# A change to a kernel

A Trainium2 kernel in Tile for eight cores. Each change is traced through the code before it is run; then its result is given, and at the end why.

## The inputs

From the reference program:

~~~python
kernel_name = 'mk_seq_preln_d2_jaxref_r8_714adf'
~~~

The reference program's inputs, by name, type and shape, before any split over the cores:

~~~text
L0_attn_x: bfloat16 [8, 512, 128]
L0_attn_w_in: bfloat16 [128, 128]
L0_attn_log_lambda: bfloat16 [128]
L0_attn_w_out: bfloat16 [128, 128]
L0_attn_D_skip: bfloat16 [128]
L0_attn_ln1_g: bfloat16 [128]
L0_attn_ln1_b: bfloat16 [128]
L0_attn_ln2_g: bfloat16 [128]
L0_attn_ln2_b: bfloat16 [128]
L0_attn_w1: bfloat16 [256, 128]
L0_attn_b1: bfloat16 [256]
L0_attn_w2: bfloat16 [128, 256]
L0_attn_b2: bfloat16 [128]
L0_ffn_router_w: bfloat16 [8, 128]
L0_ffn_w1: bfloat16 [8, 256, 128]
L0_ffn_w2: bfloat16 [8, 128, 256]
L1_attn_Wq: bfloat16 [128, 128]
L1_attn_Wk: bfloat16 [128, 128]
L1_attn_Wv: bfloat16 [128, 128]
L1_attn_Wo: bfloat16 [128, 128]
L1_ffn_gate_w: bfloat16 [128, 8]
L1_ffn_bias: bfloat16 [8]
L1_ffn_up_w: bfloat16 [8, 128, 512]
L1_ffn_up_b: bfloat16 [8, 512]
L1_ffn_down_w: bfloat16 [8, 512, 128]
L1_ffn_down_b: bfloat16 [8, 128]
L1_ffn_sw_up: bfloat16 [128, 512]
L1_ffn_sb_up: bfloat16 [512]
L1_ffn_sw_down: bfloat16 [512, 128]
L1_ffn_sb_down: bfloat16 [128]
~~~

## The kernel

This version passes the check below. Parts that the changes do not touch are left out, as marked.

~~~python
import concourse.bass as bass
from concourse import mybir
from concourse.replica_groups import get_cc_xor_peer_info
F32 = mybir.dt.float32
BF = mybir.dt.bfloat16
I32 = mybir.dt.int32
U32 = mybir.dt.uint32
AF = mybir.ActivationFunctionType
OP = mybir.AluOpType
AX = mybir.AxisListType
PSUM = bass.MemoryType.PSUM
EPS = 1e-5
LNEXP = "natural_log_exp_and_others"
GELU = "gelu_and_others"
def input_shard_spec():
    return {"L0_attn_x": (("core_a", "core_b", "hbm"), None, None)}
def kernel(tc, ins, outs):
    body(tc, ins, outs)
def body(tc, ins, outs):
    nc = tc.nc
    out = outs[0]
    ENG = mybir.EngineType
# ... lines 23 to 26 left out
    T = 512
    NT = 4
    with (
        tc.tile_pool(name="const", bufs=1) as cp,
        tc.tile_pool(name="act", bufs=1) as ap,
        tc.tile_pool(name="work", bufs=2) as wp,
    ):
        x_nat = cp.tile([128, NT, 128], BF, name="x_nat")
        wa = cp.tile([128, 6, 128], BF, name="wa")
        fw1T = cp.tile([128, 1, 2048], BF, name="fw1T")
        fw2T = cp.tile([128, 2, 1024], BF, name="fw2T")
        upw = cp.tile([128, 9, 512], BF, name="upw")
        dww = cp.tile([128, 9, 4, 128], BF, name="dww")
# ... lines 40 to 44 left out
        wq4 = cp.tile([128, 4, 128], BF, name="wq4")
# ... lines 46 to 50 left out
        ubc = cp.tile([128, 9, 512], BF, name="ubc")
# ... lines 52 to 56 left out
        vca = cp.tile([128, 4], BF, name="vca")
        vcb = cp.tile([128, 4], BF, name="vcb")
        def col(eng, tl, i, nme, w=1):
            eng.dma_start(tl[:, i:i + w], ins[nme][:].rearrange("(w d) -> d w", w=w), allow_slow_non_contiguous=True)
# ... lines 61 to 63 left out
        eps1 = cp.tile([128, 1], F32, name="eps1")
        nc.vector.memset(eps1[:], EPS)
        eps2 = cp.tile([128, 1], F32, name="eps2")
        nc.vector.memset(eps2[:], EPS * EPS / (1 + EPS))
        pri = cp.tile([1, 8], F32, name="pri")
        for e in range(8):
            nc.vector.memset(pri[:, e:e + 1], e / 16)
        wz = cp.tile([128, 128], BF, name="wz")
        nc.vector.memset(wz[:], 0.0)
        ident = cp.tile([128, 128], BF, name="ident")
# ... lines 74 to 79 left out
        lmn = cp.tile([128, 2], F32, name="lmn")
        nc.gpsimd.tensor_scalar(lmn[:, 0:1], vca[:, 2:3], 0.0, None, OP.min)
        nc.gpsimd.tensor_scalar(lmn[:, 1:2], vca[:, 2:3], -1.0, 0.0, OP.mult, OP.min)
        col(nc.gpsimd, vcb, 2, "L0_attn_b1", 2)
        b2r = cp.tile([1, 128], BF, name="b2r")
        nc.gpsimd.dma_start(b2r[:], ins["L0_attn_b2"][:].rearrange("(o d) -> o d", o=1))
        ones = cp.tile([1, 128], BF, name="ones")
        nc.vector.memset(ones[:], 1.0)
        vrow = cp.tile([8, 128], BF, name="vrow")
        nc.gpsimd.dma_start(vrow[:], ins["L0_ffn_router_w"][:])
        gw = cp.tile([128, 8], BF, name="gw")
        nc.gpsimd.dma_start(gw[:], ins["L1_ffn_gate_w"][:])
        gwb = cp.tile([128, 8], BF, name="gwb")
        nc.gpsimd.dma_start(gwb[:], ins["L1_ffn_gate_w"][:][0:1, :].to_broadcast([128, 8]))
        gbias = cp.tile([1, 8], BF, name="gbias")
        nc.gpsimd.dma_start(gbias[:], ins["L1_ffn_bias"][:].rearrange("(o d) -> o d", o=1))
        dbias = cp.tile([9, 128], BF, name="dbias")
        nc.gpsimd.dma_start(dbias[0:8, :], ins["L1_ffn_down_b"][:])
        nc.gpsimd.dma_start(dbias[8:9, :], ins["L1_ffn_sb_down"][:].rearrange("(o d) -> o d", o=1))
        cmask = cp.tile([128, 128], BF, name="cmask")
        nc.gpsimd.memset(cmask[:], 0.0)
        nc.gpsimd.affine_select(cmask[:], cmask[:], [[-1, 128]], OP.is_ge, -1e30, base=0, channel_multiplier=1)
        VA = ap.tile([128, NT, 16, 9], BF, name="VA")
        nc.gpsimd.memset(VA[:], 1.0)
        gm = cp.tile([128, 4], BF, name="gm")
# ... lines 105 to 107 left out
        sel = cp.tile([128, 8, 128], BF, name="sel")
        nc.gpsimd.memset(sel[:], 0.0)
        nc.gpsimd.affine_select(sel[:], sel[:], [[-1, 8], [0, 128]], OP.not_equal, 1.0, base=0, channel_multiplier=1)
        nTs = [cp.tile([128, 128], BF, name="nT%d" % a) for a in range(2)]
        for nT in nTs:
            nc.gpsimd.memset(nT[:], 0.0)
        nhalf = cp.tile([128, 1], F32, name="nhalf")
        nc.gpsimd.memset(nhalf[:], -0.5)
        vc = cp.tile([128, 8], F32, name="vc")
        g1, b1l, lgl, Dsk, g2 = (vc[:, i:i + 1] for i in range(5))
        def stats(srcs, nme):
            n = len(srcs)
            st = wp.tile([128, n, 6], F32, name="st_" + nme)
            mv = wp.tile([128, n, 2], F32, name="mv_" + nme)
            for i, s in enumerate(srcs):
                nc.vector.bn_stats(st[:, i, :], s)
                nc.vector.bn_aggr(mv[:, i, :], st[:, i, :])
            return mv
        def rstd(mv, n, nme, eps=None):
            r = wp.tile([128, n], F32, name="r_" + nme)
            nc.scalar.activation(r[:], mv[:, :, 1], AF.Ln, bias=(eps or eps1)[:])
            nc.scalar.activation(r[:], r[:], AF.Exp, scale=-0.5)
            return r
        def norm(dst, src, mv, r, i, eng=None):
            (eng or nc.vector).tensor_scalar(dst, src, mv[:, i, 0:1], r[:, i:i + 1], OP.subtract, OP.mult)
        rwT = cp.tile([128, 8], BF, name="rwT")
        wqT = cp.tile([128, 4, 128], BF, name="wqT")
        wkm = cp.tile([128, 4, 128], BF, name="wkm")
        nc.gpsimd.memset(wkm[:], 0.0)
        z1T = ap.tile([128, T], BF, name="z1T")
        acc = ap.tile([128, NT, 128], F32, name="acc")
        waT = cp.tile([128, 6, 128], BF, name="waT")
        with tc.tile_pool(name="psA", bufs=1, space=PSUM) as pa:
            def pt(shape=None, dt=F32):
                return pa.tile(shape or [128, 512], dt, name="pa", tag="pa", bufs=4)
            wt2 = pa.tile([128, 1024], BF, name="wt2")
            wmt = pa.tile([128, 512], F32, name="wm")
            def fl(n):
                for _ in range(n):
                    nc.tensor.matmul(wmt[:, 0:128], wz[:], wz[:], start=True, stop=True, skip_group_check=True)
            H = (0, 1)
            zr = ap.tile([128, NT, 128], BF, name="zr")
            z0 = ap.tile([128, NT, 128], BF, name="z0")
            st0 = wp.tile([128, NT, 6], F32, name="st0")
            mv0 = wp.tile([128, NT, 2], F32, name="mv0")
            r2 = wp.tile([128, NT], F32, name="r2")
            r1 = wp.tile([128, NT], F32, name="r1")
            g1p = cp.tile([128, 1], F32, name="g1p")
            dgD = cp.tile([128, 128], BF, name="dgD")
            nmr = cp.tile([128, NT], F32, name="nmr")
            lsum = cp.tile([128, 1], F32, name="lsum")
            lam2 = cp.tile([128, 2], F32, name="lam2")
            woT = cp.tile([128, 128], BF, name="woT")
            w1g = cp.tile([128, 2, 128], BF, name="w1g")
            b1p = cp.tile([128, 2], F32, name="b1p")
# ... lines 163 to 178 left out
            nc.vector.tensor_copy(vc[:, 0:4], vca[:])
            nc.vector.tensor_scalar(g1p[:], vca[:, 0:1], float((1 + EPS) ** -0.5), None, OP.mult)
            nc.vector.tensor_add(lsum[:], lmn[:, 0:1], lmn[:, 1:2])
            zps = []
# ... lines 183 to 186 left out
            for h in H:
                zp = pt([128, 1024], BF)
                for i in range(2):
# ... lines 190 to 193 left out
                    if t == 1:
                        nc.vector.tensor_scalar(lam2[:], lmn[:], lsum[:], None, OP.mult)
                    nc.tensor.transpose(zp[:, i * 128:(i + 1) * 128], zr[:, t, :], ident[:])
                    fl(1)
                zps.append(zp)
            nc.vector.tensor_copy(waT[:, 0, :], wt1[:, 0:128])
            nc.vector.scalar_tensor_tensor(nmr[:], mv0[:, :, 0], -1.0, r1[:], OP.mult, OP.mult)
            nc.vector.tensor_scalar(woT[:], wt1[:, 128:256], lam2[:, 1:2], None, OP.mult)
            nc.vector.tensor_scalar(dgD[:], ident[:], Dsk, None, OP.mult)
            us = []
            for h in H:
                u = ap.tile([128, 256], BF, name="u%d" % h)
                nc.scalar.activation(u[:], zps[h][:, 0:256], AF.Identity, bias=b1l, scale=g1p[:])
                us.append(u)
            hps = [pa.tile([128, 4, 128], F32, name="hp", tag="hp", bufs=2) for _ in H]
            ys = []
            prev = 0.0
            for h in H:
                up = pt()
                nc.tensor.matmul(up[:, 0:256], waT[:, 0, :], us[h][:], start=True, stop=True)
                y = ap.tile([128, 256], BF, name="ys%d" % h)
                nc.vector.tensor_tensor_scan(y[:], lam2[:, 0:1].to_broadcast([128, 256]), up[:, 0:256], prev, OP.mult, OP.add)
                prev = y[:, 255:256]
                ys.append(y)
# ... lines 218 to 227 left out
            mvh = [wp.tile([128, 2, 2], F32, name="mvh%d" % h) for h in H]
            sth = [wp.tile([128, 2, 6], F32, name="sth%d" % h) for h in H]
            rh = [wp.tile([128, 2], F32, name="rh%d" % h) for h in H]
# ... lines 231 to 254 left out
            nc.vector.tensor_copy(vc[:, 4:8], vcb[:])
            nc.vector.tensor_scalar(w1g[:], waT[:, 2:4, :], g2, None, OP.mult)
            for j in range(4):
                nc.gpsimd.tensor_copy(wkm[:, j, :].rearrange("p (g j d) -> p g j d", g=4, j=4)[:, :, j, :],
# ... lines 259 to 262 left out
            for h in H:
                h2 = ap.tile([128, 2, 128], BF, name="h2%d" % h)
# ... lines 265 to 271 left out
                h2T = ap.tile([128, 256], BF, name="h2T%d" % h)
# ... lines 273 to 275 left out
            for h in H:
                hid = [ap.tile([128, 256], BF, name="hid%d%d" % (h, c)) for c in range(2)]
                for c in range(2):
                    hm = pt()
                    nc.tensor.matmul(hm[:, 0:256], w1g[:, c, :], h2Ts[h][:], start=True, stop=True)
                    if c == 0:
                        nc.vector.tensor_scalar(hid[c][:], hm[:, 0:256], b1p[:, 0:1], 0.0, OP.add, OP.max)
                    else:
                        nc.scalar.activation(hid[c][:], hm[:, 0:256], AF.Relu, bias=b1p[:, 1:2])
# ... lines 285 to 287 left out
            for h in H:
# ... lines 289 to 291 left out
                stz = wp.tile([128, 2, 6], F32, name="stz%d" % h)
                mv = wp.tile([128, 2, 2], F32, name="mvz%d" % h)
                for i in range(2):
                    nc.vector.bn_stats(stz[:, i, :], hps[h][:, i, :])
                for i in range(2):
                    nc.vector.bn_aggr(mv[:, i, :], stz[:, i, :])
                mvz.append(mv)
                rz.append(rstd(mv, 2, "z%d" % h))
            nc.scalar.preload_act_table_set(GELU)
            fl(24)
            zqs = [pt([128, 1024], BF) for _ in H]
            for h in H:
                z1 = ap.tile([128, 2, 128], BF, name="z1%d" % h)
# ... lines 305 to 310 left out
            for h in H:
                nc.vector.tensor_copy(acc[:, 2 * h:2 * h + 2, :], hps[h][:, 0:2, :])
        mc.__exit__(None, None, None)
        mc = tc.manual_schedule(engines={ENG.Pool})
        mc.__enter__()
        mvs = []
        def stats_mv(h, nme):
            return (wp.tile([128, 2, 6], F32, name="st_%s%d" % (nme, h)), wp.tile([128, 2, 2], F32, name="mv_%s%d" % (nme, h)))
        with tc.tile_pool(name="psB", bufs=1, space=PSUM, reuse_waits="tile") as pb:
            def p2():
                return pb.tile([128, 2, 512], F32, name="p2", tag="p2", bufs=3)
            def p1(dt=F32):
                return pb.tile([128, 512] if dt == F32 else [128, 1024], dt, name="p1", tag="p1", bufs=2)
            hps, yps = [], {}
            def b_up(e):
                hp = p2()
                for h in range(2) if e == 0 else ():
                    for c in range(2):
                        nc.tensor.matmul(hp[:, c, h * 256:(h + 1) * 256], fw1T[:, 0, c * 128:(c + 1) * 128], z1T[:, h * 256:(h + 1) * 256],
                                         start=True, stop=True)
                for c in range(2) if e else ():
                    nc.tensor.matmul(hp[:, c, :], fw1T[:, 0, e * 256 + c * 128:e * 256 + (c + 1) * 128], z1T[:], start=True, stop=True)
                hps.append(hp)
            def b_down(e):
                ha = wp.tile([128, 2, T], BF, name="ha", bufs=3)
                nc.scalar.activation(ha[:], hps[e][:], AF.Gelu)
                yp = p1()
                for t in range(NT):
                    for c in range(2):
                        nc.tensor.matmul(yp[:, t * 128:(t + 1) * 128], ha[:, c, t * 128:(t + 1) * 128],
                                         fw2T[:, c, e * 128:(e + 1) * 128], start=c == 0, stop=c == 1)
                yps[e] = yp
            def b_add(e, ts):
                for t in ts:
                    nc.vector.scalar_tensor_tensor(acc[:, t, :], yps[e][:, t * 128:(t + 1) * 128], gate[:, t, e:e + 1], acc[:, t, :], OP.mult, OP.add)
            b_up(0)
            lgp = p1()
            for t in range(NT):
                nc.tensor.matmul(lgp[:, t * 8:t * 8 + 8], z1T[:, t * 128:(t + 1) * 128], rwT[:], start=True, stop=True)
            lg = ap.tile([128, NT, 8], F32, name="lg")
            nc.vector.tensor_copy(lg[:].rearrange("p a b -> p (a b)"), lgp[:, 0:32])
            b_up(1)
            mx = ap.tile([128, NT, 8], F32, name="mx")
            for t in range(NT):
                nc.vector.max(mx[:, t, :], lg[:, t, :])
            m12 = ap.tile([128, NT], F32, name="m12")
            nc.vector.tensor_add(m12[:], mx[:, :, 0], mx[:, :, 1])
            mk = ap.tile([128, NT, 8], F32, name="mk")
            nc.vector.tensor_tensor(mk[:], lg[:], mx[:, :, 1:2].to_broadcast([128, NT, 8]), OP.is_ge)
            dl = ap.tile([128, NT, 8], F32, name="dl")
            nc.vector.scalar_tensor_tensor(dl[:], m12[:].unsqueeze(2).to_broadcast([128, NT, 8]), -0.5, lg[:], OP.mult, OP.add)
            tg = ap.tile([128, NT, 8], F32, name="tg")
            gate = ap.tile([128, NT, 8], F32, name="gate")
            for e in range(8):
# ... lines 365 to 367 left out
                if e == 0:
                    nc.scalar.activation(tg[:], dl[:], AF.Tanh)
                    nc.vector.tensor_scalar(tg[:], tg[:], 0.5, 0.5, OP.mult, OP.add)
                    nc.vector.tensor_mul(gate[:], tg[:], mk[:])
                if e < 6:
                    b_add(e, range(NT))
            nc.scalar.preload_act_table_set(LNEXP)
            def statc(h):
                st, mv = stats_mv(h, "c")
                for i in range(2):
                    nc.vector.bn_stats(st[:, i, :], acc[:, 2 * h + i, :])
                for i in range(2):
                    nc.vector.bn_aggr(mv[:, i, :], st[:, i, :])
                mvs.append(mv)
            wb = p2()
            for _ in range(8):
# ... lines 384 to 389 left out
            z2n = [ap.tile([128, 128], BF, name="z2n%d" % t) for t in range(NT)]
# ... lines 391 to 394 left out
        x3 = ap.tile([128, NT, 128], F32, name="x3")
        z3h = [ap.tile([128, 256], BF, name="z3h%d" % h) for h in range(2)]
        evd = [nc.dram_tensor("evd%d" % h, [7, 2, 128, 128], BF) for h in range(2)]
        zts = [ap.tile([128, 128], BF, name="zts%d" % t) for t in range(NT)]
        for t in range(NT):
            nc.gpsimd.memset(zts[t][:, 0:1], 1.0)
        gwd = cp.tile([128, 8], F32, name="gwd")
        gwh = cp.tile([128, 8], BF, name="gwh")
        gwl = cp.tile([128, 8], BF, name="gwl")
# ... lines 404 to 412 left out
        with tc.tile_pool(name="psM", bufs=1, space=PSUM, reuse_waits="tile") as pmm:
            def pm(dt=F32):
                return pmm.tile([128, 512] if dt == F32 else [128, 1024], dt, name="pm", tag="pm", bufs=1)
            def po(dt=F32):
                return pmm.tile([128, 512] if dt == F32 else [128, 1024], dt, name="po", tag="po", bufs=1)
            psS = tc.tile_pool(name="psS", bufs=1, space=PSUM, reuse_waits="tile")
            pc = psS.__enter__()
            def psu():
                return pc.tile([128, 2, 512], F32, name="psu", tag="psu", bufs=3)
            AC, VC = nc.scalar.copy, nc.vector.tensor_copy
            z2h = [ap.tile([128, 256], BF, name="z2h%d" % h) for h in range(2)]
            QT = [ap.tile([128, 256], BF, name="QT%d" % h) for h in range(2)]
            KT = ap.tile([128, 4, T], BF, name="KT")
            def z2T(h, eng):
                zp = pm(BF)
                for i in range(2):
                    nc.tensor.transpose(zp[:, i * 128:(i + 1) * 128], z2n[2 * h + i][:], ident[:])
                eng(z2h[h][:], zp[:, 0:256])
            def q_mm(h, dst):
                nc.tensor.matmul(dst, wqT[:, 0, :], z2h[h][:], start=True, stop=True)
            def k_mm(h, a, dst):
                for i in range(2):
                    nc.tensor.matmul(dst[:, i * 256:(i + 1) * 256], wkm[:, 2 * a + i, :], z2h[h][:], start=True, stop=True)
            def v_mm(h, dst):
                for i in range(2):
                    nc.tensor.matmul(dst[:, i * 128:(i + 1) * 128], z2h[h][:, i * 128:(i + 1) * 128], wqT[:, 2, :], start=True, stop=True)
            def q_cp(h, src):
                nc.vector.tensor_scalar(QT[h][:], src, float(8 ** -0.5), None, OP.mult)
            def k_cp(h, a, src, eng):
                eng(KT[:, 2 * a:2 * a + 2, h * 256:(h + 1) * 256], src.rearrange("p (i w) -> p i w", i=2))
            def v_cp(h, src, eng):
                eng(VA[:, 2 * h:2 * h + 2, :, 0:8], src.rearrange("p (t h d) -> p t h d", t=2, h=16))
            QM = {t: ap.tile([128, 4, 128], BF, name="QM%d" % t) for t in range(NT)}
            def q_mask(t):
                nc.gpsimd.tensor_tensor(QM[t][:], QT[t // 2][:, (t % 2) * 128:(t % 2 + 1) * 128].unsqueeze(1).to_broadcast([128, 4, 128]),
                                        gm[:].unsqueeze(2).to_broadcast([128, 4, 128]), OP.mult)
# ... lines 449 to 474 left out
            def units(qt):
                W = (qt + 1) * 128
                hpb = 512 // W
                nb = 4 // hpb
                nm = wp.tile([128, 16], F32, name="nm")
                nm0 = wp.tile([128, 16], F32, name="nm0", bufs=1)
                P = wp.tile([128, 16, W], BF, name="P%d" % qt, bufs=1)
                PT = wp.tile([128, 16 * (qt + 1), 128], BF, name="PT%d" % qt, bufs=1)
                pts[qt] = PT
                for b in range(nb):
                    n4 = 4 * hpb
                    for a in range(2):
                        if qt == 2:
                            lastset = b == nb - 1 and a == 1
                            u2 = None if lastset else psu()
                            sgs = [psu()[:, 0, 0:W] if lastset else u2[:, g, 0:W] for g in range(2)]
                            p = b * 4 + 2 * a
# ... lines 492 to 497 left out
                                    nc.vector.tensor_reduce(nm[:, p + g:p + g + 1], sgs[g], AX.X, OP.max, negate=True)
                            if not lastset:
                                nc.vector.tensor_reduce(nm[:, p:p + 2], u2[:, :, 0:W], AX.X, OP.max, negate=True)
                            if sk[0] == 14:
                                tl["mid"]()
                            for g in range(2):
                                nc.scalar.activation(P[:, p + g, :], sgs[g], AF.Exp, bias=nm[:, p + g:p + g + 1])
                            after(qt, b, a, P, PT, n4)
                            continue
                        first = sk[0] == 0
                        if first:
                            svs = [u.rearrange("p (i w) -> p i w", w=W) for u in (s0, s1)]
                        else:
                            sv = psu()[:, :, 0:hpb * W].rearrange("p g (i w) -> p g i w", w=W)
                            svs = [sv[:, g] for g in range(2)]
                        for g in range(2):
                            gg = 2 * a + g
                            gs = slice(32 * gg, 32 * gg + 32)
                            for i in range(hpb):
                                if first:
                                    nc.tensor.matmul(svs[g][:, i, :], QT[0][gs, 128:256], KT[gs, b * hpb + i, 0:W],
                                                     start=i == 0, stop=False, skip_group_check=True, tile_position=(32 * gg, 0))
                                else:
                                    nc.tensor.matmul(svs[g][:, i, :], QM[qt][:, gg, :], KT[:, b * hpb + i, 0:W], start=i == 0, stop=False, skip_group_check=True)
                            nc.tensor.matmul(svs[g][:, :, W - 128:W], ident[:], cmask[:].unsqueeze(1).to_broadcast([128, hpb, 128]),
                                             start=False, stop=True, skip_group_check=True)
                        p0 = (b * 4 + 2 * a) * hpb
                        if not first:
                            nc.vector.tensor_reduce(nm[:, p0:p0 + 2 * hpb].rearrange("p (g i) -> p g i", g=2), sv, AX.X, OP.max, negate=True)
                        for g in range(2):
                            nmx = nm0 if first and g else nm
                            if first:
                                nc.vector.tensor_reduce(nmx[:, g * hpb:(g + 1) * hpb], svs[g], AX.X, OP.max, negate=True)
                            for i in range(hpb):
                                p = p0 + g * hpb + i
                                nc.scalar.activation(P[:, p, :], svs[g][:, i, :], AF.Exp, bias=nmx[:, p:p + 1])
                        after(qt, b, a, P, PT, n4)
            folds = []
            def units0():
                P = wp.tile([128, 16, 128], BF, name="P0", bufs=1)
                PT = wp.tile([128, 16, 128], BF, name="PT0", bufs=1)
                pts[0] = PT
                def fold_T(a, nb):
                    tp = pm(BF)
                    nc.tensor.transpose(tp[0:8, 0:128], nb[:], ident[:])
                    AC(nTs[a][0:8, :], tp[0:8, 0:128])
                    return nTs[a]
                def fold_mm(a, sv, nT):
                    for g in range(2):
                        nc.tensor.matmul(sv[:, g, :], nT[:], sel[:, 4 * g:4 * g + 4, :].rearrange("p h w -> p (h w)"), start=False, stop=True, skip_group_check=True)
                    nc.scalar.activation(P[:, 8 * a:8 * a + 8, :].rearrange("p (g h) w -> p g (h w)", g=2), sv, AF.Exp)
                for a in range(2):
                    sv = psu()[:]
                    s4 = sv.rearrange("p g (i w) -> p g i w", w=128)
                    for g in range(2):
                        for i in range(4):
                            nc.tensor.matmul(s4[:, g, i, :], QM[0][:, 2 * a + g, :], KT[:, i, 0:128], start=i == 0, stop=False, skip_group_check=True)
                        nc.tensor.matmul(s4[:, g], ident[:], cmask[:].unsqueeze(1).to_broadcast([128, 4, 128]), start=False, stop=False, skip_group_check=True)
                    nb = wp.tile([128, 8], BF, name="nb")
                    nc.vector.tensor_reduce(nb[:].rearrange("p (g i) -> p g i", g=2), s4, AX.X, OP.max, negate=True)
                    folds.append((a, sv, nb))
                    sk[0] += 1
                nT0 = fold_T(0, folds[0][2])
                def mid():
                    nT1 = fold_T(1, folds[1][2])
                    fold_mm(0, folds[0][1], nT0)
                    fold_mm(1, folds[1][1], nT1)
                    nc.sync.dma_start_transpose(PT[:], P[:].rearrange("p h w -> p (h w)"))
                return mid
            def after(qt, b, a, P, PT, n4):
                tl["P", qt] = P
                if a == 1 and (qt, b) != (2, 3):
                    nc.sync.dma_start_transpose(PT[:, b * n4 * (qt + 1):(b + 1) * n4 * (qt + 1), :],
                                                P[:, b * n4:(b + 1) * n4, :].rearrange("p h w -> p (h w)"))
                for hk in hooks.get(sk[0], []):
                    hk()
                sk[0] += 1
            def warm(tile_, n):
                for _ in range(n):
                    nc.tensor.matmul(tile_[:], ident[:], KT[:, 0, :], start=True, stop=True, skip_group_check=True)
            def tPV(qt, b, dst=None):
                hpb = 512 // ((qt + 1) * 128)
                PT = pts[qt]
                if b == 0:
                    tl["o", qt] = dst or po()
                o = tl["o", qt]
                for g in range(4):
                    for i in range(hpb):
                        p = (b * 4 + g) * hpb + i
                        h = 4 * g + b * hpb + i
                        for kt in range(qt + 1):
                            nc.tensor.matmul(o[:, h * 9:h * 9 + 9], PT[:, p * (qt + 1) + kt, :], VA[:, kt, h, :],
                                             start=b == 0 and g == 0 and i == 0 and kt == 0, stop=kt == qt, skip_group_check=True)
            def tN(qt):
                tNa(qt)
                tNb(qt)
            def tNa(qt):
                ov = tl["o", qt][:, 0:144].rearrange("p (h d) -> p h d", h=16)
                rc = wp.tile([128, 16], F32, name="rc")
                nc.vector.reciprocal(rc[:], ov[:, :, 8])
                tl["r", qt] = ov, rc
            def tNb(qt):
                ov, rc = tl["r", qt]
                on = wp.tile([128, 16, 8], BF, name="on")
                nc.vector.tensor_mul(on[:], ov[:, :, 0:8], rc[:].unsqueeze(2).to_broadcast([128, 16, 8]))
                tl["on", qt] = on
            def tTa(qt, tile_):
                nc.tensor.transpose(tile_[:, 0:128], tl["on", qt][:].rearrange("p h d -> p (h d)"), ident[:])
                tl["ot", qt] = tile_
            def tTb(qt, eng=None):
                oT = wp.tile([128, 128], BF, name="oT")
                (eng or VC)(oT[:], tl["ot", qt][:, 0:128])
                tl["oT", qt] = oT
            def tT(qt, eng=None):
                tTa(qt, pm(BF))
                tTb(qt, eng)
            def tXm(qt, tile_):
                nc.tensor.matmul(tile_[:, 0:128], tl["oT", qt][:], wqT[:, 3, :], start=True, stop=True)
                tl["wo", qt] = tile_
            def tX(qt, act=False, split=False):
                tXm(qt, pm())
                tXd(qt, act, split)
            def tXa(qt):
                nc.vector.tensor_add(x3[:, qt, :], acc[:, qt, :], tl["wo", qt][:, 0:128])
            def tXd(qt, act=False, split=False):
                tXa(qt)
                tXs(qt, act, split)
            def tXs(qt, act=False, split=False):
                mv = stats([x3[:, qt, :]], "t")
                zt = zts[qt]
                if act:
                    r = rstd(mv, 1, "t")
                    tl["n", qt] = lambda: norm(zt[:, 1:128], x3[:, qt, 1:128], mv, r, 0)
                    return
                r = wp.tile([128, 1], F32, name="r_t2")
                nc.gpsimd.tensor_scalar(r[:], mv[:, 0, 1:2], EPS, None, OP.add)
                nc.gpsimd.tensor_tensor(r[:], r[:], nhalf[:], OP.pow)
                tl["n", qt] = lambda: norm(zt[:, 1:128], x3[:, qt, 1:128], mv, r, 0, None if split else nc.gpsimd)
                if not split:
                    tl["n", qt]()
            TL = [[1, 3], [0, 2]]
            WHERE = {t: (h, i) for h in range(2) for i, t in enumerate(TL[h])}
            def tZa(qt, tile_):
                nc.tensor.transpose(tile_[:, 0:128], zts[qt][:], ident[:])
                tl["z", qt] = tile_
            def tZb(qt):
                h, i = WHERE[qt]
                nc.vector.tensor_copy(z3h[h][:, i * 128:(i + 1) * 128], tl["z", qt][:, 0:128])
            def tZ(qt):
                tZa(qt, pm(BF))
                tZb(qt)
            st = [{}, {}]
            gens = []
            def step(n=1):
                for _ in range(n):
                    while gens:
                        try:
                            next(gens[0])
                            break
                        except StopIteration:
                            gens.pop(0)
            def route_mm(h):
                z3 = z3h[h]
                lgp = pm()
                for t in range(2):
                    nc.tensor.matmul(lgp[:, t * 8:t * 8 + 8], z3[:, t * 128:(t + 1) * 128], gwh[:], start=True, stop=False)
                    nc.tensor.matmul(lgp[:, t * 8:t * 8 + 8], z3[:, t * 128:(t + 1) * 128], gwl[:], start=False, stop=True)
                w9 = wp.tile([128, 2, 9], BF, name="w9")
                nc.gpsimd.memset(w9[:, :, 8:9], 1.0)
                st[h].update(w9=w9, kp=lgp[0:1, 16:24], lg=lgp[:, 0:16].rearrange("p (a b) -> p a b", a=2))
            def route_mask(h):
                lg = st[h]["lg"]
                mx2 = wp.tile([128, 2, 8], F32, name="mx2")
                for t in range(2):
                    nc.vector.max(mx2[:, t, :], lg[:, t, :])
                mk2 = wp.tile([128, 2, 8], BF, name="mk2")
                nc.vector.tensor_tensor(mk2[:], lg, mx2[:, :, 1:2].to_broadcast([128, 2, 8]), OP.is_ge)
                st[h].update(mx2=mx2, mk2=mk2)
            def route_tanh(h):
                sc = wp.tile([128, 2, 10], F32, name="sc")
                nc.scalar.activation(sc[:, :, 0:8], st[h]["lg"], AF.Tanh, scale=0.5)
                nc.scalar.activation(sc[:, :, 8:10], st[h]["mx2"][:, :, 0:2], AF.Tanh, scale=0.5)
                st[h]["sc"] = sc
            def key_mm(h):
                for t in range(2):
                    nc.tensor.matmul(st[h]["kp"], st[h]["w9"][:, 0, 8:9], st[h]["mk2"][:, t, :], start=t == 0, stop=t == 1, skip_group_check=True)
            idx = ap.tile([1, 24], U32, name="idx")
            IX, FX, FA = (0, 13), (8, 10), 12
            def route_idx(h):
                key = wp.tile([1, 8], F32, name="key")
                nc.vector.scalar_tensor_tensor(key[:], st[h]["kp"], 0.0, pri[:], OP.is_gt, OP.add)
                yield
                srt = wp.tile([1, 8], F32, name="srt")
                nc.vector.max(srt[:], key[:])
                yield
                nc.vector.max_index(idx[:, IX[h]:IX[h] + 8], srt[:], key[:])
                nc.vector.tensor_scalar(idx[:, FX[h]:FX[h] + 2].bitcast(I32), srt[:, 4:8:2], 1.0, None, OP.is_lt)
                if h:
                    nc.vector.scalar_tensor_tensor(idx[:, FA:FA + 1].bitcast(I32), srt[:, 4:5], 1.0, idx[:, FX[0]:FX[0] + 1].bitcast(I32), OP.is_lt, OP.mult)
                yield
            def route_w(h):
                sc, w9 = st[h]["sc"], st[h]["w9"]
                nc.vector.tensor_scalar(sc[:], sc[:], 0.5, 0.5, OP.mult, OP.add)
                yield
                den = wp.tile([128, 2, 1], F32, name="den")
                nc.vector.scalar_tensor_tensor(den[:], sc[:, :, 8:9], 1e-6, sc[:, :, 9:10], OP.add, OP.add)
                yield
                nc.vector.reciprocal(den[:], den[:])
                yield
                scd = wp.tile([128, 2, 8], F32, name="scd")
                nc.vector.tensor_mul(scd[:], sc[:, :, 0:8], den[:].to_broadcast([128, 2, 8]))
                yield
                w2g = wp.tile([128, 2, 8], F32, name="w2g")
                nc.vector.tensor_mul(w2g[:], scd[:], st[h]["mk2"][:])
                yield
                nc.vector.tensor_copy(w9[:, :, 0:8], w2g[:])
                st[h]["w2g"] = w2g
                yield
            h1 = {}
            def h1b():
                h1["qv"], h1["k"] = po(), pm()
                q_mm(1, h1["qv"][:, 0:256])
                k_mm(1, 0, h1["k"][:])
                q_cp(1, h1["qv"][:, 0:256])
                q_mask(3)
                q_mask(0)
                q_mask(2)
                k_cp(1, 0, h1["k"][:], AC)
            def h1c():
                k = pm()
                k_mm(1, 1, k[:])
                k_cp(1, 1, k[:], VC)
            def h1d():
                v_mm(1, h1["qv"][:, 256:512])
                v_cp(1, h1["qv"][:, 256:512], VC)
            hooks.update({
                0: [lambda: z2T(1, VC)],
                1: [h1b],
                3: [h1c],
                4: [h1d],
                8: [lambda: tPV(1, 0)],
                9: [lambda: tPV(1, 1)],
                14: [lambda: tN(1), lambda: tT(1), lambda: tPV(3, 0), lambda: tX(1)],
                15: [lambda: tPV(3, 1)],
                16: [lambda: tPV(3, 2)],
                17: [lambda: tZ(1), lambda: tPV(3, 3), lambda: tN(3)],
                18: [lambda: tT(3), lambda: warm(po(), 1)],
                19: [lambda: warm(po(), 1), lambda: tX(3, True), lambda: warm(po(), 2)],
                20: [lambda: tl["n", 3](), lambda: warm(po(), 3)],
            })
            units(1)
            units(3)
            tl["mid"] = units0()
            units(2)
            nc.scalar.preload_act_table_set(GELU)
            P2, PT2 = tl["P", 2], pts[2]
            def t2(tq, j):
                for kt in range(3):
                    nc.tensor.transpose(tq[:, kt * 128:(kt + 1) * 128], P2[:, 12 + j, kt * 128:(kt + 1) * 128], ident[:])
            def c2(tq, j):
                nc.vector.tensor_copy(PT2[:, (12 + j) * 3:(13 + j) * 3, :].rearrange("p a b -> p (a b)"), tq[:, 0:384])
            def tqs():
                t = pc.tile([128, 2, 1024], BF, name="psu", tag="psu", bufs=3)
                return [t[:, 0, :], t[:, 1, :]]
            tPV(2, 0)
            route_mm(0)
            route_mask(0)
            tq0 = tqs()
            t2(tq0[0], 0)
            t2(tq0[1], 1)
            tPV(2, 1)
            c2(tq0[0], 0)
# ... lines 770 to 773 left out
            gens.append(route_idx(0))
            step(1)
            c2(tq0[1], 1)
            step(1)
            c2(tq1[0], 2)
            step(1)
            c2(tq1[1], 3)
            psS.__exit__(None, None, None)
            psD = tc.tile_pool(name="psD", bufs=1, space=PSUM, reuse_waits="tile")
            pd = psD.__enter__()
            def d2():
                return pd.tile([128, 2, 512], F32, name="d2", tag="d2", bufs=2)
            def d1():
                return pd.tile([128, 512], F32, name="d1", tag="d1", bufs=2)
            mines = [ap.tile([128, 128], BF, name="mine%d" % t) for t in range(NT)]
            SH = 8
            for h in range(2):
                st[h]["acc2"] = wp.tile([128, 2, 128], F32, name="acc2")
            def routerTa(h, tile_=None):
                wtb = tile_ or pm(BF)
                for t in range(2):
                    nc.tensor.transpose(wtb[0:9, t * 128:(t + 1) * 128], st[h]["w9"][:, t, :], ident[:])
                st[h]["wtb"] = wtb
            def routerTb(h):
                wT = wp.tile([9, 256], BF, name="wT")
                st[h]["wT"] = wT
                nc.vector.tensor_copy(wT[:], st[h]["wtb"][0:9, 0:256])
            def routerT(h):
                routerTa(h)
                routerTb(h)
            def load(lo, n, engines=None):
                kw = dict(engines=engines) if engines else {}
                _, v = nc.values_load_multi_w_load_instructions(
                    idx[0:1, lo:lo + n].bitcast(I32), min_val=0, max_val=7,
                    skip_runtime_bounds_check_because="comparison results and indices of the maxima of eight entries", **kw)
                return v
            def loadx(h, eng, key):
                for k, v in enumerate(load(IX[h], 4, [eng])):
                    st[h][key, k] = v
            def load1():
                v = load(FX[0], 9)
                st[0]["f4"], st[0]["f6"], st[1]["f4"], st[1]["f6"] = v[0:4]
                for k in range(4):
                    st[1]["v", k] = st[1]["w", k] = v[5 + k]
                return v[4]
            def load2(h, k):
                st[h]["v", k], st[h]["v", k + 1] = st[h]["w", k], st[h]["w", k + 1] = load(IX[h] + k, 2, [ENG.PE, ENG.DVE])
            def d_up(h, k):
                ha = wp.tile([128, 4, 256], BF, name="hb2", bufs=10)
                hp = d2()
                e = slice(SH, SH + 1) if k == SH else bass.ds(st[h]["v", k], 1)
                for c in range(4):
                    nc.tensor.matmul(hp[:, c // 2, (c % 2) * 256:(c % 2 + 1) * 256], upw[:, e, c * 128:(c + 1) * 128], z3h[h][:], start=True, stop=True)
                nc.scalar.activation(ha[:].rearrange("p (a c) t -> p a (c t)", a=2), hp[:], AF.Gelu)
                st[h]["ha", k] = ha
            def d_dmm(h, k, fill=0):
                ha = st[h]["ha", k]
                yp = d1()
                warm(yp, fill)
                e = bass.ds(st[h]["v", k], 1)
                for t in range(2):
                    for c in range(4):
                        nc.tensor.matmul(yp[:, t * 128:(t + 1) * 128], ha[:, c, t * 128:(t + 1) * 128], dww[:, e, c, :],
                                         start=c == 0 and t == 0, stop=c == 3, skip_group_check=True)
                st[h]["yp", k] = yp
            def d_add(h, k, nstep=1):
                yp, acc2, w2g = st[h]["yp", k], st[h]["acc2"], st[h]["w2g"]
                for t in range(2):
                    ys, wc = yp[:, t * 128:(t + 1) * 128], w2g[:, t, bass.ds(st[h]["w", k], 1)]
                    if k == 0:
                        nc.vector.tensor_scalar(acc2[:, t, :], ys, wc, None, OP.mult)
                    else:
                        nc.vector.scalar_tensor_tensor(acc2[:, t, :], ys, wc, acc2[:, t, :], OP.mult, OP.add)
                    step(nstep)
            def d_down(h, k, nstep=1, fill=0):
                d_dmm(h, k, fill)
                d_add(h, k, nstep)
            def d_smm(h):
                sp, ha = po(), st[h]["ha", SH]
                for t in range(2):
                    for c in range(4):
                        nc.tensor.matmul(sp[:, t * 128:(t + 1) * 128], ha[:, c, t * 128:(t + 1) * 128], dww[:, SH, c, :],
                                         start=c == 0 and t == 0, stop=False, skip_group_check=True)
                for t in range(2):
                    nc.tensor.matmul(sp[:, t * 128:(t + 1) * 128], st[h]["wT"][:, t * 128:(t + 1) * 128], dbias[:],
                                     start=False, stop=True, skip_group_check=True)
                st[h]["sp"] = sp
            def d_sadd(h):
                acc2 = st[h]["acc2"][:].rearrange("p a b -> p (a b)")
                nc.vector.tensor_add(acc2, acc2, st[h]["sp"][:, 0:256])
            def d_extra(fa):
                def pair(h, k):
                    load2(h, k)
                    for i in range(2):
                        d_up(h, k + i)
                    for i in range(2):
                        d_down(h, k + i, 0)
                with tc.If(fa == 0, preferred_fallthrough_block=False):
                    for h in range(2):
                        with tc.If(st[h]["f4"] == 0, preferred_fallthrough_block=False):
                            pair(h, 4)
                            with tc.If(st[h]["f6"] == 0, preferred_fallthrough_block=False):
                                pair(h, 6)
                            if h == 0:
                                for _ in d_fin(h):
                                    pass
            def d_fin(h):
                acc2 = st[h]["acc2"]
                am = wp.tile([128, 2], F32, name="am")
                nc.vector.tensor_reduce(am[:], acc2[:], AX.X, OP.max, apply_absolute_value=True)
                yield
                nc.vector.tensor_scalar(am[:], am[:], 1e-5, None, OP.add)
                yield
                nc.vector.reciprocal(am[:], am[:])
                yield
                for t in range(2):
                    nc.vector.scalar_tensor_tensor(mines[TL[h][t]][:], acc2[:, t, :], am[:, t:t + 1], x3[:, TL[h][t], :], OP.mult, OP.add)
                    yield
            pv0 = d1()
            route_tanh(0)
            d_up(0, SH)
            tPV(0, 0, pv0)
            loadx(0, ENG.PE, "v")
            d_up(0, 0)
            tN(0)
            loadx(0, ENG.DVE, "w")
            tPV(2, 2)
            tTa(0, pm(BF))
            tPV(2, 3)
            tTb(0)
            tXm(0, pm())
            tN(2)
            d_up(0, 1)
            tTa(2, po(BF))
            gens.append(route_w(0))
            tXa(0)
            tTb(2)
            tXm(2, pm())
            tXs(0, split=True)
            step(1)
            d_up(0, 2)
            tXd(2, split=True)
            step(2)
            tl["n", 0]()
            step(3)
            d_dmm(0, 0)
            d_up(0, 3)
            tZa(0, po(BF))
            d_dmm(0, 1)
            tZb(0)
            tl["n", 2]()
            tZa(2, pm(BF))
            d_add(0, 0)
            tZb(2)
            route_mm(1)
            d_up(1, SH)
            route_mask(1)
            key_mm(1)
            routerTa(0, po(BF))
            gens.append(route_idx(1))
            d_dmm(0, 2)
            step(1)
            route_tanh(1)
            d_add(0, 1)
            step(1)
            fa = load1()
            d_up(1, 0)
            routerTb(0)
            d_add(0, 2)
            d_up(1, 1)
            d_smm(0)
            d_dmm(0, 3)
            gens.append(route_w(1))
            step(1)
            d_sadd(0)
            step(2)
            d_add(0, 3)
            step(4)
            d_up(1, 2)
            d_dmm(1, 0)
            routerTa(1)
            gens.append(d_fin(0))
            step(1)
            routerTb(1)
            d_add(1, 0)
            d_up(1, 3)
            d_smm(1)
            d_dmm(1, 1)
            d_sadd(1)
            d_add(1, 1)
            d_down(1, 2)
            step(2)
            d_down(1, 3)
            d_extra(fa)
            gens.append(d_fin(1))
            step(9)
            psD.__exit__(None, None, None)
        def store(h):
            t0 = TL[h][0]
            dst = out[1:8, :, :].rearrange("r (a b p) d -> r a b (p d)", a=2, b=2)
            dst = dst[:, :, 1] if h == 0 else dst[:, :, 0]
            nc.sync.dma_start(dst, evd[h][:].rearrange("r i p d -> r i (p d)"))
        def own(t):
            nc.sync.dma_start(out[0, t * 128:(t + 1) * 128, :], mines[t][:])
        GO = TL[0] + TL[1]
        with tc.collective(replica_groups=[list(range(8))], shared_outs=[e[:] for e in evd], sems=2) as cc:
            for arm in tc.SwitchCoreId([ENG.Pool, ENG.SP], n=128):
                me = arm.logical % 8
                if me == 0:
                    incs = 0
                    for r in range(1, 8):
                        info = get_cc_xor_peer_info(arm.logical ^ r, r, node_id_4=arm.node_id_4)
                        incs += bin(info.peer_dma_mask).count("1")
                    cc.wait_entry_barrier(synchronizes=[e[:] for e in evd])
                    for h in range(2):
                        cc.wait_inc(cc.sems[h], 2 * incs, acquire=[evd[h][:]])
                    store(0)
                    for t in GO:
                        own(t)
                    store(1)
                else:
                    info = get_cc_xor_peer_info(arm.logical, me, node_id_4=arm.node_id_4)
                    for t in GO:
                        h, i = WHERE[t]
                        cc.remote_dma(evd[h][me - 1, i], mines[t][:], remote_sem=cc.sems[h], pid=info.peer_pid,
                                      routing_id=info.peer_routing_id, dma_engine_mask=info.peer_dma_mask)
        mc.__exit__(None, None, None)
        md.__exit__(None, None, None)
~~~

## The check

Each version is built for the chip and then run in the instruction-level simulator with its race detector on. The run must end, and the outputs must be finite and agree with the reference within bounds. A version can fail by a data race, a semaphore race, a deadlock, NaN or inf, wrong values, a read of memory that it has not written, or a refusal by the build. The simulator fills memory that was never written with NaN and refuses most reads of bytes that still belong to an earlier tile. Tile gives a tile its slot at its first write; tiles of one tag take their slots in the order in which the code first writes them, while other ready work may be reordered; a deadlock over slots is found when the kernel is built.

## Change 1, to the kernel above

~~~diff
--- before.py
+++ after.py
@@ -630,8 +630,7 @@
                     tl["n", qt] = lambda: norm(zt[:, 1:128], x3[:, qt, 1:128], mv, r, 0)
                     return
                 r = wp.tile([128, 1], F32, name="r_t2")
-                nc.gpsimd.tensor_scalar(r[:], mv[:, 0, 1:2], EPS, None, OP.add)
-                nc.gpsimd.tensor_tensor(r[:], r[:], nhalf[:], OP.pow)
+                nc.gpsimd.tensor_scalar(r[:], mv[:, 0, 1:2], EPS, -0.5, OP.add, OP.pow)
                 tl["n", qt] = lambda: norm(zt[:, 1:128], x3[:, qt, 1:128], mv, r, 0, None if split else nc.gpsimd)
                 if not split:
                     tl["n", qt]()
~~~

### Trace

1. The diff has one hunk, in `tXs`. Two Pool instructions on `r`, an add of `EPS` and then a `tensor_tensor` with `nhalf` under `OP.pow`, become one Pool `tensor_scalar` with immediates `EPS` and `-0.5` and ops `OP.add`, `OP.pow`. Buffers touched: `mv` (tag `mv_t`, [128,1,2] F32, SBUF), `r` (tag `r_t2`, [128,1] F32, SBUF, two slots), and `nhalf`, which loses this reader. No PSUM bank, explicit semaphore or index changes.

2. Shapes. `mv[:, 0, 1:2]` is [128,1], and `r[:]` is [128,1]. Both are F32 in the `work` pool, which is SBUF, so Pool's lack of a PSUM port is not met. Input and output start at partition 0 and cover 128 partitions.

3. Arithmetic. The old pair gives (var + 1e-5), stored as F32, then raised to `nhalf`, which `nc.gpsimd.memset(nhalf[:], -0.5)` fills with -0.5. The new form gives (var op0 1e-5) op1 -0.5, in the order scalar1/op0, scalar2/op1. The kernel uses that order with two immediates on Pool: `nc.gpsimd.tensor_scalar(lmn[:, 1:2], vca[:, 2:3], -1.0, 0.0, OP.mult, OP.min)`. There min(-x, 0) is the intended value, so op0 runs first. With var = 1 the result is about 0.999995; with var = 0 it is about 316. The base stays positive, because a variance from `bn_aggr` is not negative, so pow makes no NaN.

4. Is `OP.pow` legal as the second op of a Pool `tensor_scalar`? The old code ran `OP.pow` on Pool through `tensor_tensor`, so the Pool ALU operation itself is built and simulated there. `tensor_scalar` on Pool with two ops is built at `lmn` and, through `norm(..., nc.gpsimd)`, with subtract and mult. Does the pairing of add with pow mix classes? Both are arithmetic on fp32; neither is a bitwise op, for which immediates would be raw bits. The Trainium skill does not say whether pow is barred from the scalar form on Pool. That `nhalf` was built as a tensor could hint at such a bar, or merely at a choice of speed. No printed line shows a refusal, so this remains the open risk.

5. Does the scalar form change precision? The Trainium skill's GPSIMD page says the ordinary elementwise path computes in fp32, so the intermediate between the two ops is at least what the F32 store held. An immediate -0.5 is exact in fp32. `EPS` was already an immediate in the removed instruction. The result then normalises a BF16 `zts`, which leaves only rounding-level movement. Routing through `gwh` and `gwl` would see the same `zts` values as before, apart from a last-bit change in pow.

6. Ordering. Previously the second Pool instruction read `r` after the first wrote it; that pair is gone, and with it a dependency within Pool. What remains is: `nc.vector.bn_aggr(mv[:, i, :], st[:, i, :])` writes `mv` on VectorE, Pool reads it, and `norm` reads `r[:, i:i + 1]` on Pool or VectorE. Does the manual schedule on Pool remove semaphores? `manual_schedule(engines={ENG.Pool})` is entered before this code, yet the Tile access history still covers reads and writes of each tile. The old first instruction had the same read of `mv` from VectorE, and the old second had the same write of `r`, so the new instruction carries both edges.

7. Slots of `r_t2`. The calls taking this branch are `tX(1)`, then `tXs(0, split=True)`, then `tXd(2, split=True)`; `tX(3, True)` returns earlier through `rstd`. Three allocations use two slots: t=1 slot 0, t=0 slot 1, t=2 slot 0 again. The third waits for the norm of t=1, issued immediately in `tX(1)` because `split` is false. For t=0, `tl["n", 0]()` runs after `tXd(2, split=True)`, but its slot is not needed by t=2. `mv_t` and `st_t` have four allocations: 1, 3, 0, 2. When t=0 takes slot 0, t=1 has finished; when t=2 takes slot 1, `tl["n", 3]()` has been called at hook 20. No cycle forms, and the first write of `r` still comes at the same program point.

8. `nhalf` left without this reader: the memset stays as a harmless write, whether or not an unseen line reads it. `r` is written in full by the one instruction, so no unwritten byte reaches `norm`.

9. Weighing: no race, slot cycle or wrong value follows from the printed lines. The riskiest new access is the pow immediate in Pool's `tensor_scalar`; the two-immediate form at `lmn` and the earlier Pool `OP.pow` support its legality without fully proving it. The forecast is a pass, with a build refusal as the remaining alternative.

Verdict before the run: it passes the check (chance of passing: 80 in 100).

### Result

The version was refused by the build.

~~~text
AssertionError: tensor_scalar on nc.gpsimd: op0=add and op1=pow must each be one of bypass, add, subtract, mult, max, min, is_equal, is_gt, is_ge, is_le, is_lt, the Pool engine's TENSOR_SCALAR op set (neuron-cc: NCC_IXCG966 "Instruction engine check failed (Pool)"; a bit-vector op pair is a Vector-engine-only form there, NCC_IBIR766). not_equal and the bit-vector ops run on nc.vector.tensor_scalar; divide, pow, mod and abs_max on neither engine's tensor_scalar
~~~

## Why change 1 failed

Another version passed the same check. Against the failing version:

~~~diff
--- before.py
+++ after.py
@@ -630,7 +630,8 @@
                     tl["n", qt] = lambda: norm(zt[:, 1:128], x3[:, qt, 1:128], mv, r, 0)
                     return
                 r = wp.tile([128, 1], F32, name="r_t2")
-                nc.gpsimd.tensor_scalar(r[:], mv[:, 0, 1:2], EPS, -0.5, OP.add, OP.pow)
+                nc.gpsimd.tensor_scalar(r[:], mv[:, 0, 1:2], EPS, None, OP.add)
+                nc.gpsimd.tensor_tensor(r[:], r[:], nhalf[:], OP.pow)
                 tl["n", qt] = lambda: norm(zt[:, 1:128], x3[:, qt, 1:128], mv, r, 0, None if split else nc.gpsimd)
                 if not split:
                     tl["n", qt]()
@@ -932,30 +933,30 @@
             gens.append(route_idx(1))
             d_dmm(0, 2)
             step(1)
+            routerTb(0)
             route_tanh(1)
             d_add(0, 1)
             step(1)
+            d_smm(0)
             fa = load1()
             d_up(1, 0)
-            routerTb(0)
-            d_add(0, 2)
+            d_add(0, 2, 0)
             d_up(1, 1)
-            d_smm(0)
-            d_dmm(0, 3)
             gens.append(route_w(1))
             step(1)
+            d_dmm(0, 3)
             d_sadd(0)
+            step(1)
+            d_up(1, 2)
+            d_add(0, 3)
             step(2)
-            d_add(0, 3)
-            step(4)
-            d_up(1, 2)
             d_dmm(1, 0)
             routerTa(1)
             gens.append(d_fin(0))
             step(1)
             routerTb(1)
+            d_up(1, 3)
             d_add(1, 0)
-            d_up(1, 3)
             d_smm(1)
             d_dmm(1, 1)
             d_sadd(1)
@@ -986,10 +987,14 @@
                     cc.wait_entry_barrier(synchronizes=[e[:] for e in evd])
                     for h in range(2):
                         cc.wait_inc(cc.sems[h], 2 * incs, acquire=[evd[h][:]])
-                    store(0)
-                    for t in GO:
-                        own(t)
-                    store(1)
+                    for h in range(2):
+                        for t in TL[h]:
+                            if h == 0:
+                                own(t)
+                        store(h)
+                        if h == 0:
+                            for t in TL[1]:
+                                own(t)
                 else:
                     info = get_cc_xor_peer_info(arm.logical, me, node_id_4=arm.node_id_4)
                     for t in GO:
~~~

The changed line `nc.gpsimd.tensor_scalar(r[:], mv[:, 0, 1:2], EPS, -0.5, OP.add, OP.pow)` asks Pool's `tensor_scalar` for op0=add and op1=pow. The builder asserts that each op belongs to a fixed set: bypass, add, subtract, mult, max, min and five comparisons. `add` is in the set and `pow` is not, so the assertion fires on op1. It fires while the kernel is being built, before any schedule or run exists. The message adds that `pow` runs on neither engine's `tensor_scalar`, so the instruction form is at fault, not the choice of engine.

The rule that decides the case comes from the message; no skill page printed here lists the ops of this form.

The first hunk of the repair brings back `nc.gpsimd.tensor_scalar(r[:], mv[:, 0, 1:2], EPS, None, OP.add)`, whose op is in the set, and `nc.gpsimd.tensor_tensor(r[:], r[:], nhalf[:], OP.pow)`, a different instruction to which this op set does not apply and which the passing kernel builds. That cures the fault: the refused instruction is gone and the same value is computed. The exponent must then be a tensor, which is what `nhalf` and its `memset` to -0.5 supply.

On a chip. The build refuses this version, so no program exists and nothing reaches a chip.

The trace in hindsight. Step 4 went wrong. It asked the right question, whether `OP.pow` is legal as second op of a Pool `tensor_scalar`, but took the earlier Pool `tensor_tensor` with `OP.pow` as showing that "the Pool ALU operation itself is built", and let that carry over to another instruction form. Step 9 repeats this as support. Legality is per instruction and op. The printed Pool `tensor_scalar` calls use only min, mult, add and subtract, all in the allowed set; `pow` appears only through `tensor_tensor`, with a whole [128, 1] tile filled with -0.5 for the purpose. Step 4 noticed that hint and set it aside as perhaps "a choice of speed". The full list is printed only in the message, yet that detour was visible before the run.

Step 7 is loose: the norm of t=1 in `tX(1)` is issued on Pool at that place, not thereby finished. Slot reuse is safe because Tile waits for the earlier tile's readers. This did not affect the verdict.

To carry over. When two instructions are fused into one `tensor_scalar`, check each op against that form's own op set on that engine; the same op passing in `tensor_tensor` there proves nothing, and for Pool's `tensor_scalar` `pow` is outside the set.
